# A change to a kernel

A Trainium2 kernel in raw Bass. Each change is traced through the code before it is run; then its result is given, and at the end why.

## The inputs

The reference program's inputs, by name, type and shape:

~~~text
x: float32 [4, 256, 256]
itok_BxS_13_99985: int32 [4, 256]
ctx_2048: float32 [4, 256, 256]
L0_attn_Wq1: float32 [256, 128]
L0_attn_Wq2: float32 [128, 512]
L0_attn_Wk1: float32 [256, 128]
L0_attn_Wk2: float32 [128, 512]
L0_attn_Wv: float32 [256, 512]
L0_attn_Wo: float32 [512, 256]
L0_attn_norm_w: float32 [512]
L0_ffn_weight: float32 [256, 256]
L0_ffn_bias: float32 [256]
L1_attn_w_project: float32 [768, 256]
L1_attn_w_out: float32 [256, 256]
L1_xattn_ln_w: float32 [256]
L1_xattn_ln_b: float32 [256]
L1_xattn_wq: float32 [2048, 256]
L1_xattn_wq_scale: float32 []
L1_xattn_q_in_scale: float32 [256]
L1_xattn_wqx: float32 [2048, 256]
L1_xattn_wqx_scale: float32 []
L1_xattn_qx_in_scale: float32 [256]
L1_xattn_wk: float32 [1024, 256]
L1_xattn_wk_scale: float32 []
L1_xattn_k_in_scale: float32 [256]
L1_xattn_wv: float32 [1024, 256]
L1_xattn_wv_scale: float32 []
L1_xattn_v_in_scale: float32 [256]
L1_xattn_w_kv_x: float32 [2048, 256]
L1_xattn_qln_w: float32 [128]
L1_xattn_qln_b: float32 [128]
L1_xattn_kln_w: float32 [128]
L1_xattn_kln_b: float32 [128]
L1_xattn_qxln_w: float32 [128]
L1_xattn_qxln_b: float32 [128]
L1_xattn_kxln_w: float32 [128]
L1_xattn_kxln_b: float32 [128]
L1_xattn_wproj: float32 [256, 4096]
L1_xattn_proj_w_scale: float32 []
L1_xattn_proj_in_scale: float32 []
L1_xattn_proj_smooth: float32 [4096]
L1_ffn_w_router: float32 [256, 128]
L1_ffn_w_gate: float32 [256, 1024]
L1_ffn_w_up: float32 [256, 1024]
L1_ffn_w_down: float32 [128, 256]
L1_ffn_amplitudes: float32 [128, 8, 2]
L1_ffn_expert_scale: float32 [128]
L1_ffn_shared_w_gate: float32 [256, 256]
L1_ffn_shared_w_up: float32 [256, 256]
L1_ffn_shared_w_down: float32 [256, 256]
~~~

## The kernel

This version passes the check below. Parts that the changes do not touch are left out, as marked.

~~~python
from contextlib import ExitStack
import numpy as np
import concourse.bass as bass
from concourse import mybir
F32 = mybir.dt.float32
F32R = mybir.dt.float32r
BF16 = mybir.dt.bfloat16
I32 = mybir.dt.int32
U16 = mybir.dt.uint16
U32 = mybir.dt.uint32
ALU = mybir.AluOpType
ACT = mybir.ActivationFunctionType
AX = mybir.AxisListType
P = 128
B, S, D = 4, 256, 256
# ... lines 16 to 21 left out
NH1, HD1 = 16, 16
G, HPG, HD = 8, 2, 128
# ... lines 24 to 33 left out
class Order:
    def __init__(self, eng, sem, base=0):
        self.eng, self.sem, self.base, self.n = eng, sem, base, 0
    def mark(self, ins):
        ins.then_inc(self.sem, 1)
        self.n += 1
    def wait(self):
        self.eng.wait_ge(self.sem, self.base + self.n)
    def link(self, ins):
        self.mark(ins)
        self.wait()
class Banks:
    def __init__(self, sem, name, first, count):
        self.first, self.count = first, count
        self.full = [sem(f"{name}_full{b}") for b in range(count)]
        self.drained = [sem(f"{name}_drained{b}") for b in range(count)]
    def bank(self, i):
        return self.first + i % self.count
    def claim(self, pe, i, base=0):
        before = base + i // self.count
        if not (isinstance(before, int) and before == 0):
            pe.wait_ge(self.drained[i % self.count], before)
        return self.bank(i)
    def filled(self, ins, i):
        ins.then_inc(self.full[i % self.count], 1)
    def wait_full(self, eng, i, base=0):
        eng.wait_ge(self.full[i % self.count], base + i // self.count + 1)
        return self.bank(i)
    def wait_drained(self, eng, i, base=0):
        eng.wait_ge(self.drained[i % self.count], base + i // self.count + 1)
    def drain(self, ins, i):
        ins.then_inc(self.drained[i % self.count], 1)
# ... lines 66 to 75 left out
        order.link(v.scalar_tensor_tensor(out=y2, in0=y2, scalar=-0.5, in1=val, op0=ALU.mult, op1=ALU.mult))
        order.link(v.scalar_tensor_tensor(out=out, in0=y2, scalar=1.5, in1=out, op0=ALU.add, op1=ALU.mult))
# ... lines 78 to 90 left out
        bank = banks.claim(pe, first + k)
# ... lines 92 to 96 left out
        bank = banks.wait_full(act, first + k)
# ... lines 98 to 102 left out
    def sem(self, name):
        s = self.held.enter_context(self.nc.semaphore(name, num=FIRST_SEM + len(self.own)))
        self.own.append(s.num)
        return s
# ... lines 107 to 113 left out
KINDS = ("q", "qx", "k", "v")
def round_steps(v, order, y, e, out):
    order.link(v.tensor_scalar(e.bitcast(U16), y.bitcast(U16), 0x7F80, None, ALU.bitwise_and))
    order.link(v.tensor_scalar(e, e, 2.0 ** -6, 24.0, ALU.max, ALU.mult))
    order.link(v.tensor_tensor(y, y, e, ALU.add))
    return v.tensor_tensor(out, y, e, ALU.subtract)
class Fills:
    def __init__(self, sem, banks):
# ... lines 122 to 134 stand in the diff
    def filled(self, ins, name):
        ins.then_inc(self.full[self.place[name][0]], 1)
    def wait_full(self, eng, name):
        bank, before = self.place[name]
        eng.wait_ge(self.full[bank], before + 1)
        return bank
    def drain(self, ins, name):
        ins.then_inc(self.drained[self.place[name][0]], 1)
    def wait_drained(self, eng, name):
        bank, before = self.place[name]
        eng.wait_ge(self.drained[bank], before + 1)
NF = E2 // P
NH = 2 * NE
NG, HG = 8, 4
# ... lines 149 to 155 stand in the diff
    def take(*names):
        nonlocal at
        for name in names:
            f.plan(ring[at % len(ring)], name)
            at += 1
# ... lines 161 to 182 left out
    ring, at = list(range(4)), 0
# ... lines 184 to 190 left out
    for n in range(NH + 1):
        if n == 4:
            take(("xT", "T", 0, 0), ("xT", "T", 0, 1), ("Yt", 0, 0), ("Yt", 0, 1))
        if n == 7:
# ... lines 195 to 221 stand in the diff
        plan_front(fills)
        both = range(2)
        x_loaded = [st.sem(f"x_loaded{h}") for h in both]
        w1_loaded, w2_loaded, wo_loaded = st.sem("w1_loaded"), st.sem("w2_loaded"), st.sem("wo_loaded")
        ctx_loaded, tern_loaded = st.sem("ctx_loaded"), st.sem("tern_loaded")
        proj_loaded, out_loaded = st.sem("proj_loaded"), st.sem("out_loaded")
        token_loaded, small_loaded, vec_loaded = st.sem("token_loaded"), st.sem("small_loaded"), st.sem("vec_loaded")
        bias_loaded, token_rows = st.sem("bias_loaded"), st.sem("token_rows")
        dve_order, pool_order = st.sem("dve_order"), st.sem("pool_order")
        ident_ready, ternary_ready, wo_ready = st.sem("ident_ready"), st.sem("ternary_ready"), st.sem("wo_ready")
        parity_ready = st.sem("parity_ready")
        moments, root = st.sem("moments"), st.sem("root")
        normed = [st.sem(f"normed{h}") for h in both]
        gated = [st.sem(f"gated{h}") for h in both]
        out_ready = [st.sem(f"out_ready{h}") for h in both]
# ... lines 237 to 243 stand in the diff
        xn, xT = c.xn, c.xT
        hid = [c.work[:, b:b + 2, :] for b in base]
        forget = [c.work[:, b + 2:b + 4, :] for b in base]
# ... lines 247 to 250 left out
        gate = [c.work[:, b + 12:b + 16, :] for b in base]
        square = [[c.work[:, n, :] for n in (b + 16, b + 17, 40, 41)] for b in base]
        hT = [c.work[:, b + 2:b + 6, :] for b in base]
# ... lines 254 to 264 stand in the diff
        raw = c.work[:, 18:27, :].rearrange("p s (r i) -> p s r i", r=2)
        raw_tern = c.work[:, 36, :].rearrange("p (r i) -> p r i", r=2)
        tern = c.work[:, 37:39, :].rearrange("p s (r i) -> p s r i", r=2)
# ... lines 268 to 278 left out
        def group(i):
            h, g = divmod(i, NG)
            s, rest = divmod(g, 4)
# ... lines 282 to 288 stand in the diff
                def whole(w):
                    return a[w].rearrange("(k p) n -> p k n", p=P)
# ... lines 291 to 312 left out
            def _(pe):
# ... lines 314 to 359 left out
                def recur_gates(h, f):
                    cols = slice(f * P, (f + 1) * P)
# ... lines 362 to 446 left out
                def score(i, pair):
                    h, s, j, e = group(i)
                    if i % NG == 0 and pair == 0:
# ... lines 450 to 479 stand in the diff
                        for y in range(2):
# ... lines 481 to 499 stand in the diff
                pe.wait_ge(ident_ready, 1)
                recur_in(0)
# ... lines 502 to 521 left out
                for what in "xqkv":
                    heads_in(0, what)
                for n in range(7, NH + 1):
                    expert(1, n)
# ... lines 526 to 539 stand in the diff
                        heads_out(0)
                    if i == QUANT_STEP:
                        turn_tokens("Q", 0, twice[0], normed_count("Q2"))
# ... lines 543 to 546 left out
            def _(act):
                def take_tokens(stage, h):
                    for k in range(KD):
                        name = ("xT", stage, h, k)
                        bank = fills.wait_full(act, name)
                        fills.drain(act.activation(xT[h][:, k, :], c.ps[:, bank, :], ACT.Copy), name)
                def take_square(name, dst):
                    bank = fills.wait_full(act, name)
                    fills.drain(act.activation(dst.rearrange("p k n -> p (k n)"), c.ps[:, bank, :], ACT.Copy), name)
# ... lines 556 to 575 left out
                def take_expert(h, n):
# ... lines 577 to 582 left out
                    fills.drain(ins, name)
                def take_queries(h):
                    act.wait_ge(parity_ready, 1)
                    for j in range(2):
                        name = ("q", h, j)
                        bank = fills.wait_full(act, name)
# ... lines 589 to 594 stand in the diff
                        name = ("v", h, y)
                        bank = fills.wait_full(act, name)
                        src = c.ps[:, bank, :].rearrange("p (b n) -> p b n", n=2 * HD1)
                        for e in range(2):
                            dst = v_tok[h][:, e, 2 * y:2 * y + 2, :].rearrange("p a n -> p (a n)").rearrange(
                                "p (b n) -> p b n", n=2 * HD1)
                            cols = slice(e * HD1, (e + 1) * HD1)
# ... lines 602 to 622 stand in the diff
                        bank = fills.wait_full(act, name)
                        w, b = VEC["ln_w"] + k, VEC["ln_b"] + k
                        fills.drain(act.activation(xT[h][:, k, :], c.ps[:, bank, :], ACT.Identity,
                                                   scale=c.vec[:, w:w + 1], bias=c.vec[:, b:b + 1]), name)
                    for k in range(KD):
                        fills.wait_drained(act, ("xT", "Q", h, k))
                def scale_kind(h, n):
                    m = len(KINDS) * h + n
                    if n >= 2:
                        act.wait_ge(split_kind, m - 1)
                    for k in range(KD):
                        col = VEC[KINDS[n]] + k
                        act.activation(y16[h][:, n % 2, k * HALF:(k + 1) * HALF], xT[h][:, k, :], ACT.Copy,
                                       scale=c.vec_inv[:, col:col + 1]).then_inc(scaled_kind, 1)
                for at, src, rows in vecs:
                    act.dma_start(c.vec_rows[at:at + rows, :], src.rearrange("(r p) -> r p", p=P)).then_inc(vec_loaded, 16)
# ... lines 639 to 665 left out
                take_tokens("T", 0)
                for n in range(4, 7):
# ... lines 668 to 693 stand in the diff
            @block.vector
            def _(v):
                order = Order(v, dve_order)
                def take_moments(stage, h, src):
                    for t in range(HT):
                        order.mark(v.bn_stats(c.half_stats[:, h, t, :], src[:, t, :]))
                    order.wait()
# ... lines 701 to 718 left out
                def add(kind, h, scale=None):
                    for t in range(HT):
# ... lines 721 to 723 left out
                        if scale is None:
                            ins = v.tensor_tensor(x[h][:, t, :], x[h][:, t, :], y, ALU.add)
                        else:
                            ins = v.scalar_tensor_tensor(out=x[h][:, t, :], in0=y, scalar=scale[:, t:t + 1], in1=x[h][:, t, :],
# ... lines 728 to 732 left out
                def ternary_weight():
# ... lines 734 to 741 left out
                    order.wait()
                    order.link(v.tensor_tensor(above, above, below, ALU.subtract))
                    order.link(v.tensor_tensor(above, above, w, ALU.subtract))
                    v.tensor_tensor(above, above, w, ALU.add).then_inc(ternary_ready, 1)
# ... lines 746 to 748 left out
                def masks():
                    for j in range(1, NE):
                        order.mark(v.tensor_scalar(c.mask[:, j, :], c.tok_col[:], float(j * (VOCAB // NE)), None, ALU.is_ge))
                    order.mark(v.tensor_scalar(c.mask[:, 0, :], c.tok_col[:], float(VOCAB // NE), None, ALU.is_lt))
                    order.wait()
                    for j in range(1, NE - 1):
# ... lines 755 to 763 stand in the diff
                    fills.drain(v.tensor_copy(c.tok_col[:], c.ps[:, bank, P:P + NT]), "vec")
                    fills.wait_drained(v, "vec")
                    order.wait()
# ... lines 767 to 784 left out
                def recur(h, f):
# ... lines 786 to 789 left out
                    for s in range(2):
                        cols = slice(s * S, (s + 1) * S)
# ... lines 792 to 795 left out
                    fills.drain(v.tensor_tensor(gate[h][:, f, :], gate[h][:, f, :], c.ps[:, bank, :], ALU.mult), ("Q", h, f))
# ... lines 797 to 816 left out
                def choose(h, e):
                    for t in range(HT):
                        name = ("acc", h, e, t // 2)
                        bank = fills.wait_full(v, name)
                        ins = v.scalar_tensor_tensor(out=x[h][:, t, :], in0=c.ps[:, bank, t % 2 * D:t % 2 * D + D],
                                                     scalar=c.mask[:, e, HT * h + t:HT * h + t + 1], in1=x[h][:, t, :],
                                                     op0=ALU.mult, op1=ALU.add)
                        if t % 2:
                            fills.drain(ins, name)
                    for y in range(2):
                        fills.wait_drained(v, ("acc", h, e, y))
# ... lines 828 to 861 stand in the diff
                    v.wait_ge(scaled_kind, KD * m + KD)
                    order.link(v.tensor_scalar(y, y, FP8_MAX, -FP8_MAX, ALU.min, ALU.max))
                    if n >= 2:
                        v.wait_ge(split_kind, m - 1)
                    order.link(v.tensor_scalar(e.bitcast(U16), y.bitcast(U16), 0x7F80, None, ALU.bitwise_and))
                    order.link(v.tensor_scalar(e, e, 2.0 ** -6, 24.0, ALU.max, ALU.mult))
                    v.tensor_tensor(y, y, e, ALU.add).then_inc(rounded, 1)
# ... lines 869 to 909 left out
                normalise("C", 0, x[0], xn[0], normed[0])
                choose(1, 1)
# ... lines 912 to 950 stand in the diff
                for n in range(len(KINDS)):
                    quantise(1, n)
            @block.gpsimd
            def _(pool):
                order = Order(pool, pool_order)
# ... lines 956 to 961 stand in the diff
                def constants():
# ... lines 963 to 968 stand in the diff
                    pool.tensor_copy(c.causal16[:], c.causal[:])
                    order.link(pool.iota(c.iota_i[:], pattern=[[1, EXP]], base=0, channel_multiplier=0))
# ... lines 971 to 976 left out
                def root_of(stage, h):
                    i = roots.index((stage, h))
                    pool.wait_ge(moments, HT * (i + 1))
                    order.link(pool.tensor_scalar(c.spread[:, h, :], c.half_mv[:, h, :, 1], LN_EPS, 1.0, ALU.add, ALU.mult))
                    pool.tensor_tensor(c.half_rstd[:, h, :], c.spread[:, h, :], c.minus_half[:, 0:HT], ALU.pow).then_inc(root, 1)
# ... lines 982 to 985 left out
                def add_bias(h):
                    pool.wait_ge(bias_loaded, 16)
                    pool.wait_ge(normed[h], normed_count("T"))
                    pool.tensor_tensor(x[h], x[h], c.bias[:].unsqueeze(1).broadcast_to([P, HT, D]), ALU.add).then_inc(biased, 1)
# ... lines 990 to 1003 stand in the diff
                    y, e = y16[h][:, n % 2, :], e16[h][:, n % 2, :]
                    pool.tensor_tensor(c.xq[:, n, :, h, :], y.rearrange("p (k n) -> p k n", k=KD),
                                       e.rearrange("p (k n) -> p k n", k=KD), ALU.subtract).then_inc(split_kind, 1)
# ... lines 1007 to 1011 left out
                rms(0)
# ... lines 1013 to 1018 stand in the diff
                root_of("C", 0)
                root_of("T", 1)
# ... lines 1021 to 1036 stand in the diff
                    split(1, n)
WEIGHTS, PROBS_T, HEADS_T, OUT, ADD, SCORES = 0, 2, 6, 9, 11, 12
SLOT_FILLS, RING = 16, 4
# ... lines 1040 to 1046 left out
class SlotRing(Banks):
    def before(self, n, j):
        fills = [(m, i) for m in range(n + 1) for i in range(j % RING, SLOT_FILLS, RING) if present(m, i)]
        return fills.index((n, j))
    def claim(self, pe, j, n):
        before = self.before(n, j)
        if not (isinstance(before, int) and before == 0):
            pe.wait_ge(self.drained[j % RING], before)
        return self.bank(j)
    def wait_full(self, eng, j, n):
        eng.wait_ge(self.full[j % RING], self.before(n, j) + 1)
        return self.bank(j)
    def wait_drained(self, eng, j, n):
        eng.wait_ge(self.drained[j % RING], self.before(n, j) + 1)
# ... lines 1061 to 1070 left out
        self.weights = self.n < ITEMS - B
# ... lines 1072 to 1082 left out
W_COLS = {0: (0, 256), 1: (256, 256), 2: (512, 128), 3: (640, 128)}
CENTRED = (0, 1, 2, 4)
def group_attention_stage(nc, c, a):
    with Stage(nc) as st:
        proj = Banks(st.sem, "proj", 0, 4)
        ring = SlotRing(st.sem, "ring", 4, RING)
        first = Banks(st.sem, "first", 4, RING)
# ... lines 1090 to 1105 left out
        with nc.Block() as block:
# ... lines 1107 to 1129 left out
            def _(pe):
                def weights(banks, j, base, w):
                    bank = banks.claim(pe, j, base)
                    if w < 6:
                        rows = ([0, 1], [2, 3], [4], [5], [6], [7])[w]
# ... lines 1135 to 1153 left out
                def project(t, o):
                    b, par = o.s, group_parity(o.g)
                    bank = proj.claim(pe, 2 * t, o.n)
                    def product(bank, at, kind):
                        col, width = W_COLS[kind]
# ... lines 1159 to 1173 left out
                def turn_probs(o):
                    for side in range(2):
                        pe.wait_ge(probs_ready, 2 * o.n + (side - 3))
                        for kt in range(2):
                            j = PROBS_T + 2 * side + kt
                            bank = ring.claim(pe, j, o.n)
                            for i in range(4):
                                last = pe.transpose(c.ps[:, bank, i * P:(i + 1) * P],
                                                    c.probs[:, side, i // 2, i % 2, kt * P:(kt + 1) * P], c.ident[:])
                            ring.filled(last, j)
# ... lines 1184 to 1193 left out
                def average(o):
                    pe.wait_ge(proj_read, 4 * o.n - 4)
                    for side in range(2):
                        bank = ring.claim(pe, OUT + side, o.n)
                        for kt in range(2):
                            j = PROBS_T + 2 * side + kt
                            if j % RING != (OUT + side) % RING:
                                ring.wait_drained(pe, j, o.n)
                            last = pe.matmul(c.ps[:, bank, :], c.values[:, o.seq_of_average, kt, side, :], c.probsT[:, 2 * side + kt, :],
                                             start=kt == 0, stop=kt == 1)
                        ring.filled(last, OUT + side)
# ... lines 1205 to 1248 left out
            def _(act):
                def weights(banks, j, base, w, g):
                    bank = banks.wait_full(act, j, base)
                    par = group_parity(g)
                    if w < 4:
                        col, width = W_COLS[w]
# ... lines 1255 to 1268 left out
                def take_projection(t, o):
                    for i in range(2):
                        bank = proj.wait_full(act, 2 * t + i, o.n)
                        for h in range(3):
                            act.activation(c.squares[:, t, 3 * i + h, :], c.ps[:, bank, h * HD:(h + 1) * HD], ACT.Square,
                                           accum_out=c.head_sum[:, t, 3 * i + h:3 * i + h + 1])
                        act.activation(c.values[:, o.s, t, i, :], c.ps[:, bank, 3 * HD:4 * HD], ACT.Copy).then_inc(proj_read, 1)
                def take_probs(o):
                    for i in (0, 2):
                        bank = ring.wait_full(act, PROBS_T + i, o.n)
                        ring.drain(act.activation(c.probsT[:, i, :], c.ps[:, bank, :], ACT.Copy), PROBS_T + i)
# ... lines 1280 to 1356 left out
                def take_probs(o):
                    for i in (1, 3):
                        bank = ring.wait_full(v, PROBS_T + i, o.n)
                        ring.drain(v.tensor_copy(c.probsT[:, i, :], c.ps[:, bank, :]), PROBS_T + i)
# ... lines 1361 to 1368 left out
                def quantise(o):
                    for side in range(2):
                        ring.wait_drained(v, OUT + side, o.n - 1)
                    order.link(v.tensor_scalar(c.cat_y, c.cat_y, FP8_MAX, -FP8_MAX, ALU.min, ALU.max))
                    round_steps(v, order, c.cat_y, c.cat_e, c.cat[:].rearrange("p i n -> p (i n)")).then_inc(cat_ready, 1)
                def row_max(o, side):
                    for h in range(HPG):
                        j = SCORES + 2 * side + h
                        bank = ring.wait_full(v, j, o.n)
                        i = 4 * side + 2 * h
                        v.tensor_reduce(c.score_bias[:, i:i + 2], c.ps[:, bank, :].rearrange("p (t n) -> p t n", n=S),
                                        AX.X, ALU.max, negate=True).then_inc(biased, 1)
# ... lines 1381 to 1410 left out
            def _(pool):
                order = Order(pool, pool_order)
                def head_scale(o):
                    pool.wait_ge(proj_read, 4 * o.n + 4)
                    rstd = c.head_rstd[:].rearrange("p t h -> p (t h)")
                    total = c.head_sum[:].rearrange("p t h -> p (t h)")
# ... lines 1417 to 1422 left out
def mixed_experts_stage(nc, c, half):
    X_T, ROUTE, SHARED, COEF_T, COEF, Y, MIXED_T = 0, 2, 3, 11, 12, 25, 27
    BASIS = (7, 13, 17, 21)
    with Stage(nc) as st:
        banks = Banks(st.sem, "bank", 0, 8)
# ... lines 1428 to 1430 left out
        xn, xT = c.xn, c.xT
# ... lines 1432 to 1440 left out
        with nc.Block() as block:
# ... lines 1442 to 1506 left out
            def _(act):
# ... lines 1508 to 1511 left out
                for t in range(HT):
                    act.activation(exps[:, t, :], logits[:, t, :], ACT.Exp, bias=c.neg_best[:, t:t + 1],
                                   accum_out=c.exp_sum[:, t:t + 1])
# ... lines 1515 to 1531 left out
            def _(v):
# ... lines 1533 to 1566 left out
                for t in range(HT):
# ... lines 1568 to 1580 left out
                    for k in range(1, NB):
                        ins = v.scalar_tensor_tensor(out=mixed[:, t, :], in0=flat[:, k, :], scalar=c.coef_nb[:, t, k:k + 1],
# ... lines 1583 to 1590 left out
def build(nc, a, out):
    c, kept = Core(), ExitStack()
    with kept:
        held = kept
        def sb(name, *shape, dt=F32):
            return held.enter_context(nc.sbuf_tensor(name, list(shape), dt))
        c.ps = kept.enter_context(nc.psum_tensor("ps", [P, 8, 512], F32))
        c.ident = sb("ident", P, P)
# ... lines 1599 to 1627 left out
            c.xT = sb("xT" + which, P, KD, HALF)
        with ExitStack() as held:
# ... lines 1630 to 1642 left out
            c.causal = sb("causal", P, P)
# ... lines 1644 to 1652 stand in the diff
            c.w_q2 = sb("w_q2", P, E2)
# ... lines 1654 to 1661 left out
            c.work = sb("work", P, 42, 512)
# ... lines 1663 to 1685 left out
                c.heads = sb("heads", P, 2, 2, 6, HD)
                c.values = sb("values", P, B, 2, 2, HD)
                c.qT = sb("qT", P, 2, HPG, S)
                c.kT = sb("kT", P, 2, S)
                c.probs = sb("probs", P, 2, HPG, 2, S)
# ... lines 1691 to 1701 left out
                c.best = sb("best", P, HT, 8)
# ... lines 1703 to 1742 left out
~~~

## The check

Each version is built for the chip and then run in the instruction-level simulator with its race detector on. The run must end, and the outputs must be finite and agree with the reference within bounds. A version can fail by a data race, a semaphore race, a deadlock, NaN or inf, wrong values, a read of memory that it has not written, or a refusal by the build. The simulator fills memory that was never written with NaN and refuses most reads of bytes that still belong to an earlier tile.

## Change 1, to the kernel above

~~~diff
--- before.py
+++ after.py
@@ -122,13 +122,24 @@
         self.full = [sem(f"full{b}") for b in range(banks)]
         self.drained = [sem(f"drained{b}") for b in range(banks)]
         self.place, self.had = {}, [0] * banks
+        self.beside, self.owed = {}, [None] * banks
     def plan(self, bank, name):
         self.place[name] = (bank, self.had[bank])
+        self.beside[name] = self.owed[bank]
+        self.owed[bank] = None
         self.had[bank] += 1
+    def plan_pair(self, bank, name):
+        self.place[name] = (bank, self.had[bank])
+        self.beside[name] = (bank + 1, self.had[bank + 1])
+        self.had[bank] += 1
+        self.owed[bank + 1] = (bank, self.had[bank])
     def claim(self, pe, name):
         bank, before = self.place[name]
         if before:
             pe.wait_ge(self.drained[bank], before)
+        if self.beside[name]:
+            other, count = self.beside[name]
+            pe.wait_ge(self.drained[other], count)
         return bank
     def bank(self, name):
         return self.place[name][0]
@@ -149,7 +160,7 @@
 STEPS = 2 * NG
 LN_STAGES = ("R", "H", "T", "C", "Q1", "Q2")
 C_SPLIT = {2: "x", 3: "q", 4: "k", 5: "v"}
-OUT_STEP, QUANT_STEP = 10, 13
+OUT_STEP, QUANT_STEP = 9, 12
 SQUARE = ("q", "k", "v", "out")
 def plan_front(f):
     ring, at = list(range(8)), 0
@@ -195,27 +206,40 @@
             take(("xT", "C", 0, 0), ("xT", "C", 0, 1))
             take(*[("q", 0, j) for j in range(2)], *[("k", 0, j) for j in range(2)], *[("v", 0, j) for j in range(2)])
         expert(1, n)
-    ring, at = list(range(4)), 0
-    take(*[("S", 0, n) for n in range(HG)])
-    for n, name in enumerate((("xT", "T", 1, 0), ("xT", "T", 1, 1), ("Yt", 1, 0), ("Yt", 1, 1))):
-        f.plan(4 + n, name)
-    for i in range(STEPS + 3):
+    at = 0
+    def next_pair():
+        nonlocal at
+        at += 1
+        return (0, 2, 4)[(at - 1) % 3]
+    def inserted(*names):
+        bank = next_pair()
+        for n, name in enumerate(names):
+            f.plan(bank + n, name)
+    for pair in range(2):
+        f.plan_pair(next_pair(), ("S", 0, pair))
+    inserted(("xT", "T", 1, 0), ("xT", "T", 1, 1))
+    inserted(("Yt", 1, 0), ("Yt", 1, 1))
+    f.plan(6, ("T", 0))
+    for i in range(STEPS + 2):
         if i + 1 < STEPS:
-            take(*[("S", i + 1, n) for n in range(HG)])
-        if 0 <= i - 1 < STEPS:
-            for m in range(3):
-                f.plan(4 + m, ("P", i - 1, m))
-        if 0 <= i - 2 < STEPS and i % 2 == 0:
-            f.plan(7, ("O", (i - 2) // 2))
+            for pair in range(2):
+                f.plan_pair(next_pair(), ("S", i + 1, pair))
+        if i < STEPS:
+            for pair in range(2):
+                f.plan_pair(next_pair(), ("ST", i, pair))
+        if 0 <= i - 1 < STEPS and i % 2:
+            f.plan(7, ("O", (i - 1) // 2))
+        if i + 1 < STEPS:
+            f.plan(6, ("T", i + 1))
         for h in range(2):
             if h == 1 and i in C_SPLIT:
                 what = C_SPLIT[i]
-                take(*[("xT", "C", 1, k) if what == "x" else (what, 1, k) for k in range(2)])
+                inserted(*[("xT", "C", 1, k) if what == "x" else (what, 1, k) for k in range(2)])
             if i == OUT_STEP + NG * h:
-                take(("Yc", h, 0), ("Yc", h, 1))
+                inserted(("Yc", h, 0), ("Yc", h, 1))
             if h == 0 and i == QUANT_STEP:
-                take(("xT", "Q", 0, 0), ("xT", "Q", 0, 1))
-    take(("xT", "Q", 1, 0), ("xT", "Q", 1, 1))
+                inserted(("xT", "Q", 0, 0), ("xT", "Q", 0, 1))
+    inserted(("xT", "Q", 1, 0), ("xT", "Q", 1, 1))
 def front_stage(nc, c, a):
     with Stage(nc) as st:
         fills = Fills(st.sem, 8)
@@ -237,7 +261,7 @@
         squared, rms_root = st.sem("squared"), st.sem("rms_root")
         opened, hidden_ready, used = st.sem("opened"), st.sem("hidden_ready"), st.sem("used")
         biased, v_zeroed = st.sem("biased"), st.sem("v_zeroed")
-        lowered, inverted, scaled = st.sem("lowered"), st.sem("inverted"), st.sem("scaled")
+        averaged, cleared = st.sem("averaged"), st.sem("cleared")
         scaled_kind, rounded, split_kind = st.sem("scaled_kind"), st.sem("rounded"), st.sem("split_kind")
         base = (0, 18)
         x = [c.x_all[:, h] for h in both]
@@ -254,11 +278,12 @@
         opening = [c.work[:, b + 6:b + 8, :] for b in base]
         gate2 = [c.work[:, b + 8:b + 10, :] for b in base]
         qT = [c.work[:, b:b + 4, :] for b in base]
-        kT = [c.work[:, b + 4:b + 6, :] for b in base]
+        kT = [c.work[:, b + 12:b + 16, :] for b in base]
         v_tok = [c.work[:, b + 6:b + 10, :].rearrange("p (e a) (b n) -> p e (a b) n", e=2, b=2) for b in base]
         oT = [c.work[:, b + 10:b + 12, :] for b in base]
-        probs = [c.work[:, s:s + 3, :].rearrange("p a n -> p (a n)").rearrange("p (h n) -> p h n", h=HG) for s in (36, 39, 12)]
-        pT = [c.work[:, s:s + 3, :] for s in (30, 33)]
+        pT = [c.work[:, s:s + 3, :].rearrange("p a n -> p (a n)").rearrange("p (h n) -> p h n", h=HG) for s in (36, 39)]
+        lifted = [c.work[:, 16, e * S:(e + 1) * S] for e in range(2)]
+        best = [c.work[:, 17, e * S:(e + 1) * S].rearrange("p (t n) -> p t n", t=2) for e in range(2)]
         y16 = [c.work[:, b:b + 2, :].bitcast(BF16) for b in base]
         e16 = [c.work[:, b + 2:b + 4, :].bitcast(BF16) for b in base]
         twice = [c.work[:, b + 4:b + 6, :].rearrange("p a (b n) -> p (a b) n", b=2) for b in base]
@@ -282,7 +307,8 @@
             return h, s, rest // 2, rest % 2
         def normed_count(stage):
             return HT * (("R", "H", "T", "C", "Q2").index(stage) + 1)
-        T_COLS = (slice(0, P), slice(P, P + S))
+        S_COLS = (slice(0, P), slice(P, P + S))
+        T_COLS = (slice(0, S), slice(S, S + P))
         with nc.Block() as block:
             @block.sync
             def _(sp):
@@ -450,30 +476,42 @@
                         for n in range(2):
                             fills.wait_drained(pe, ("q", h, n))
                             fills.wait_drained(pe, ("k", h, n))
-                    heads = (2 * pair, 2 * pair + 1)
-                    banks = [fills.claim(pe, ("S", i, n)) for n in heads]
+                    name = ("S", i, pair)
+                    first = fills.claim(pe, name)
                     for t in range(2):
-                        for n, bank in zip(heads, banks):
-                            rows = slice(32 * n, 32 * n + 32)
-                            pe.matmul(c.ps[:, bank, T_COLS[t]], qT[h][rows, 2 * j + e, s * S + t * P:s * S + (t + 1) * P],
-                                      kT[h][rows, j, s * S:s * S + (t + 1) * P], start=t == 0, stop=False, skip_group_check=True)
-                    for n, bank in zip(heads, banks):
-                        pe.matmul(c.ps[:, bank, 0:P], c.ident16[:], c.causal16[:], start=False, stop=True, skip_group_check=True)
-                        last = pe.matmul(c.ps[:, bank, 2 * P:3 * P], c.ident16[:], c.causal16[:], start=False, stop=True,
-                                         skip_group_check=True)
-                        fills.filled(last, ("S", i, n))
-                def turn_probs(i):
-                    ring = probs[i % 3]
-                    for m in range(3):
-                        pe.wait_ge(scaled, 4 * i + (2 * m + 2 if m < 2 else 4))
-                        bank = fills.claim(pe, ("P", i, m))
-                        for n in range(4):
-                            if m < 2:
-                                head, cols = 2 * m + n // 2, slice(n % 2 * P, n % 2 * P + P)
-                            else:
-                                head, cols = n, slice(2 * P, 3 * P)
-                            last = pe.transpose(c.ps[:, bank, n * P:(n + 1) * P], ring[:, head, cols], c.ident[:])
-                        fills.filled(last, ("P", i, m))
+                        for n in range(2):
+                            rows = slice(64 * pair + 32 * n, 64 * pair + 32 * n + 32)
+                            pe.matmul(c.ps[:, first + n, S_COLS[t]], qT[h][rows, 2 * j + e, s * S + t * P:s * S + (t + 1) * P],
+                                      kT[h][rows, 2 * j + e, s * S:s * S + (t + 1) * P], start=t == 0, stop=False,
+                                      skip_group_check=True)
+                    for n in range(2):
+                        for at in (0, 2 * P):
+                            last = pe.matmul(c.ps[:, first + n, at:at + P], c.ident16[:], c.causal16[:], start=False, stop=True,
+                                             skip_group_check=True)
+                    fills.filled(last, name)
+                def turn_best(i):
+                    for pair in range(2):
+                        fills.wait_drained(pe, ("S", i, pair))
+                    name = ("T", i)
+                    bank = fills.claim(pe, name)
+                    for t in range(2):
+                        last = pe.transpose(c.ps[:, bank, t * P:(t + 1) * P], best[i % 2][:, t, :], c.ident[:])
+                    fills.filled(last, name)
+                def score_turned(i, pair):
+                    h, s, j, e = group(i)
+                    fills.wait_drained(pe, ("T", i))
+                    name = ("ST", i, pair)
+                    first = fills.claim(pe, name)
+                    for t in range(2):
+                        for n in range(2):
+                            rows = slice(64 * pair + 32 * n, 64 * pair + 32 * n + 32)
+                            pe.matmul(c.ps[:, first + n, T_COLS[t]], kT[h][rows, 2 * j + e, s * S + t * P:s * S + (t + 1) * P],
+                                      lifted[i % 2][rows, t * P:S], start=t == 0, stop=False, skip_group_check=True)
+                    for n in range(2):
+                        for at in (0, S):
+                            last = pe.matmul(c.ps[:, first + n, at:at + P], c.causal16[:], c.ident16[:], start=False, stop=True,
+                                             skip_group_check=True)
+                    fills.filled(last, name)
                 def average(i):
                     h, s, j, e = group(i)
                     if i % NG == 0:
@@ -481,19 +519,20 @@
                             fills.wait_drained(pe, ("v", h, y))
                     name = ("O", i // 2)
                     bank = fills.claim(pe, name) if e == 0 else fills.bank(name)
-                    for m in range(3):
-                        fills.wait_drained(pe, ("P", i, m))
-                    turned_ = pT[i % 2]
-                    for n in range(HG):
-                        cols = slice(j * P + 32 * n, j * P + 32 * n + 32)
-                        pe.matmul(c.ps[32 * n:32 * n + 32, bank, 0:S], v_tok[h][:, e, 2 * s, cols],
-                                  turned_[:, n // 2, n % 2 * S:(n % 2 + 1) * S], start=e == 0, stop=False, skip_group_check=True)
-                    for n in range(HG):
-                        cols = slice(j * P + 32 * n, j * P + 32 * n + 32)
-                        last = pe.matmul(c.ps[32 * n:32 * n + 32, bank, P:S], v_tok[h][:, e, 2 * s + 1, cols],
-                                         turned_[:, 2, n * P:(n + 1) * P], start=False, stop=e == 1, skip_group_check=True)
+                    for pair in range(2):
+                        fills.wait_drained(pe, ("ST", i, pair))
+                    for t in range(2):
+                        for total in range(2):
+                            for n in range(HG):
+                                cols = slice(j * P + 32 * n, j * P + 32 * n + 32)
+                                weights = c.ones32[:, e, :] if total else v_tok[h][:, e, 2 * s + t, cols]
+                                last = pe.matmul(c.ps[32 * n:32 * n + 32, bank, total * S + t * P:(total + 1) * S], weights,
+                                                 pT[i % 2][:, n, T_COLS[t]], start=e == 0 and t == 0 and total == 0,
+                                                 stop=e == 1 and t == 1, skip_group_check=True)
                     if e == 1:
                         fills.filled(last, name)
+                    else:
+                        last.then_inc(averaged, 1)
                 def heads_out(h):
                     fills.wait_drained(pe, ("O", 4 * h + 3))
                     project("Yc", h, oT[h], c.w_outT)
@@ -526,14 +565,18 @@
                 score(0, 0)
                 score(0, 1)
                 ternary(1)
-                for i in range(STEPS + 3):
+                turn_best(0)
+                for i in range(STEPS + 2):
                     if i + 1 < STEPS:
                         score(i + 1, 0)
                         score(i + 1, 1)
+                    if i < STEPS:
+                        score_turned(i, 0)
+                        score_turned(i, 1)
                     if 0 <= i - 1 < STEPS:
-                        turn_probs(i - 1)
-                    if 0 <= i - 2 < STEPS:
-                        average(i - 2)
+                        average(i - 1)
+                    if i + 1 < STEPS:
+                        turn_best(i + 1)
                     if i in C_SPLIT:
                         heads_in(1, C_SPLIT[i])
                     if i == OUT_STEP:
@@ -589,6 +632,14 @@
                         for e in range(2):
                             last = act.activation(qT[h][:, 2 * j + e, :], c.ps[:, bank, :], ACT.Copy, scale=c.parity[:, e:e + 1])
                         fills.drain(last, name)
+                def take_keys(h):
+                    for j in range(2):
+                        name = ("k", h, j)
+                        bank = fills.wait_full(act, name)
+                        for e in range(2):
+                            last = act.activation(kT[h][:, 2 * j + e, :], c.ps[:, bank, :], ACT.Identity,
+                                                  scale=c.own_rows[:, e:e + 1], bias=c.one_row[:, 1 - e:2 - e])
+                        fills.drain(last, name)
                 def take_values(h):
                     act.wait_ge(v_zeroed, h + 1)
                     for y in range(2):
@@ -602,21 +653,15 @@
                             last = act.activation(dst[:, :, cols], src[:, :, cols], ACT.Copy)
                         fills.drain(last, name)
                 def exps(i, pair):
-                    act.wait_ge(lowered, 4 * i + 2 * pair + 2)
-                    if i >= 3 and pair == 0:
-                        fills.wait_full(act, ("P", i - 3, 2))
-                    for n in (2 * pair, 2 * pair + 1):
-                        bank = fills.bank(("S", i, n))
-                        for t in range(2):
-                            at = 4 * pair + 2 * t + n % 2
-                            last = act.activation(probs[i % 3][:, n, T_COLS[t]], c.ps[:, bank, T_COLS[t]], ACT.Exp,
-                                                  bias=c.neg_max[:, i % 3, at:at + 1],
-                                                  accum_out=c.row_sum[:, i % 3, at:at + 1])
-                        fills.drain(last, ("S", i, n))
-                def take_probs(i):
-                    name = ("P", i, 0)
-                    bank = fills.wait_full(act, name)
-                    fills.drain(act.activation(pT[i % 2][:, 0, :], c.ps[:, bank, :], ACT.Copy), name)
+                    first = fills.wait_full(act, ("ST", i, pair))
+                    if i >= 2 and pair == 0:
+                        if i % 2:
+                            fills.wait_full(act, ("O", (i - 2) // 2))
+                        else:
+                            act.wait_ge(averaged, (i - 2) // 2 + 1)
+                    for n in range(2):
+                        last = act.activation(pT[i % 2][:, 2 * pair + n, :], c.ps[:, first + n, 0:S + P], ACT.Exp)
+                    fills.drain(last, ("ST", i, pair))
                 def take_affine(h):
                     for k in range(KD):
                         name = ("xT", "Q", h, k)
@@ -668,26 +713,27 @@
                     take_expert(1, n)
                 take_tokens("C", 0)
                 take_queries(0)
+                take_keys(0)
                 take_values(0)
                 take_expert(1, 7)
                 take_tokens("T", 1)
-                for i in range(STEPS + 3):
+                for i in range(STEPS + 2):
                     if i < STEPS:
                         exps(i, 0)
                         exps(i, 1)
-                    what = C_SPLIT.get(i - 1)
+                    what = C_SPLIT.get(i)
                     if what == "x":
                         take_tokens("C", 1)
                     if what == "q":
                         take_queries(1)
+                    if what == "k":
+                        take_keys(1)
                     if what == "v":
                         take_values(1)
-                    if i == QUANT_STEP + 1:
+                    if i == QUANT_STEP:
                         take_affine(0)
-                    if 0 <= i - QUANT_STEP - 2 < len(KINDS):
-                        scale_kind(0, i - QUANT_STEP - 2)
-                    if 0 <= i - 1 < STEPS:
-                        take_probs(i - 1)
+                    if 0 <= i - QUANT_STEP - 1 < len(KINDS):
+                        scale_kind(0, i - QUANT_STEP - 1)
                 take_affine(1)
                 for n in range(len(KINDS)):
                     scale_kind(1, n)
@@ -755,9 +801,12 @@
                         order.link(v.tensor_tensor(c.mask[:, j, :], c.mask[:, j, :], c.mask[:, j + 1, :], ALU.subtract))
                 def parity():
                     v.wait_ge(ident_ready, 1)
-                    order.link(v.tensor_reduce(c.parity[:], c.ident[:].rearrange("p (i e n) -> p e i n", e=2, n=HD1),
+                    order.link(v.tensor_reduce(c.own_rows[:], c.ident[:].rearrange("p (i e n) -> p e i n", e=2, n=HD1),
                                                AX.XY, ALU.add))
-                    v.tensor_scalar(c.parity[:], c.parity[:], 1.0 / float(np.sqrt(HD1)), None, ALU.mult).then_inc(parity_ready, 1)
+                    order.mark(v.tensor_reduce(c.one_row[:], c.ident[:].rearrange("p (i e n) -> p e i n", e=2, n=HD1)[:, :, :, 0],
+                                               AX.X, ALU.add))
+                    order.wait()
+                    v.tensor_scalar(c.parity[:], c.own_rows[:], 1.0 / float(np.sqrt(HD1)), None, ALU.mult).then_inc(parity_ready, 1)
                 def constants():
                     bank = fills.wait_full(v, "vec")
                     order.mark(v.tensor_copy(c.vec[:], c.ps[:, bank, 0:NVEC]))
@@ -828,34 +877,34 @@
                 def ternary_tail(h):
                     v.wait_ge(biased, h + 1)
                     add("Yt", h)
-                def take_keys(h):
-                    for j in range(2):
-                        name = ("k", h, j)
-                        bank = fills.wait_full(v, name)
-                        fills.drain(v.tensor_copy(kT[h][:, j, :], c.ps[:, bank, :]), name)
                 def row_max(i, pair):
-                    first = fills.wait_full(v, ("S", i, 2 * pair))
-                    fills.wait_full(v, ("S", i, 2 * pair + 1))
+                    h, s, j, e = group(i)
+                    name = ("S", i, pair)
+                    first = fills.wait_full(v, name)
+                    if pair == 0:
+                        if i < 2:
+                            v.wait_ge(cleared, 1)
+                        else:
+                            fills.wait_full(v, ("T", i - 2))
+                    at = 64 * pair + HD1 * (1 - e)
                     for t in range(2):
-                        at = 4 * pair + 2 * t
-                        v.tensor_reduce(c.neg_max[:, i % 3, at:at + 2], c.ps[:, first:first + 2, T_COLS[t]], AX.X, ALU.max,
-                                        negate=True).then_inc(lowered, 1)
-                def invert(i, pair):
-                    fills.wait_drained(v, ("S", i, 2 * pair + 1))
-                    if i >= 3:
-                        v.wait_ge(scaled, 4 * (i - 3) + 4)
-                    v.reciprocal(c.row_inv[:, i % 3, 4 * pair:4 * pair + 4],
-                                 c.row_sum[:, i % 3, 4 * pair:4 * pair + 4]).then_inc(inverted, 1)
-                def take_probs(i):
-                    for m in (1, 2):
-                        name = ("P", i, m)
-                        bank = fills.wait_full(v, name)
-                        fills.drain(v.tensor_copy(pT[i % 2][:, m, :], c.ps[:, bank, :]), name)
+                        last = v.tensor_reduce(best[i % 2][:, t, at:at + 33:32], c.ps[:, first:first + 2, S_COLS[t]], AX.X, ALU.max,
+                                               negate=True)
+                    fills.drain(last, name)
+                def lift(i):
+                    h, s, j, e = group(i)
+                    name = ("T", i)
+                    bank = fills.wait_full(v, name)
+                    if i >= 2:
+                        fills.wait_full(v, ("ST", i - 2, 1))
+                    fills.drain(v.tensor_tensor(lifted[i % 2], qT[h][:, 2 * j + e, s * S:(s + 1) * S], c.ps[:, bank, 0:S], ALU.add),
+                                name)
                 def take_heads(i):
                     h, s, j, e = group(i)
                     name = ("O", i // 2)
                     bank = fills.wait_full(v, name)
-                    fills.drain(v.tensor_copy(oT[h][:, j, s * S:(s + 1) * S], c.ps[:, bank, 0:S]), name)
+                    order.link(v.reciprocal(c.row_inv[:], c.ps[:, bank, S:2 * S]))
+                    fills.drain(v.tensor_tensor(oT[h][:, j, s * S:(s + 1) * S], c.ps[:, bank, 0:S], c.row_inv[:], ALU.mult), name)
                 def quantise(h, n):
                     m = len(KINDS) * h + n
                     y, e = y16[h][:, n % 2, :], e16[h][:, n % 2, :]
@@ -912,39 +961,31 @@
                 expert(1, 5)
                 expert(1, 6)
                 choose(1, 2)
-                take_keys(0)
                 expert(1, 7)
                 choose(1, 3)
                 layernorm_x("T", 1)
                 row_max(0, 0)
                 row_max(0, 1)
                 ternary_tail(1)
+                lift(0)
                 layernorm_x("C", 1)
-                for i in range(STEPS + 3):
-                    if i < STEPS:
-                        invert(i, 0)
+                for i in range(STEPS + 2):
                     if i + 1 < STEPS:
                         row_max(i + 1, 0)
-                    if i < STEPS:
-                        invert(i, 1)
-                    if C_SPLIT.get(i - 1) == "k":
-                        take_keys(1)
-                    if i == OUT_STEP + 1:
+                        row_max(i + 1, 1)
+                        lift(i + 1)
+                    if 0 <= i - 1 < STEPS and i % 2 == 0:
+                        take_heads(i - 1)
+                    if i == OUT_STEP:
                         add("Yc", 0)
-                    if i + 1 < STEPS:
-                        row_max(i + 1, 1)
-                    if 0 <= i - 1 < STEPS:
-                        take_probs(i - 1)
-                    if 0 <= i - 2 < STEPS and i % 2:
-                        take_heads(i - 2)
-                    if i == 6:
+                    if i == 7:
                         mixing()
                     if i == OUT_STEP + 1:
                         layernorm("Q1", 0, x[0], xn[0], None)
                     if i == OUT_STEP + 2:
                         layernorm("Q2", 0, xn[0], twice[0], normed[0])
-                    if 0 <= i - QUANT_STEP - 2 < len(KINDS):
-                        quantise(0, i - QUANT_STEP - 2)
+                    if 0 <= i - QUANT_STEP - 1 < len(KINDS):
+                        quantise(0, i - QUANT_STEP - 1)
                 add("Yc", 1)
                 layernorm("Q1", 1, x[1], xn[1], None)
                 layernorm("Q2", 1, xn[1], twice[1], normed[1])
@@ -956,6 +997,7 @@
                 def prepare():
                     order.link(pool.memset(c.ident[:], 0.0))
                     pool.memset(c.ones[:], 1.0)
+                    order.mark(pool.memset(c.ones32[:], 0.0))
                     order.mark(pool.memset(c.minus_half[:], -0.5))
                     pool.affine_select(out=c.ident[:], in_=c.ident[:], compare_op=ALU.not_equal, fill=1.0, base=0,
                                        pattern=[[-1, P]], channel_multiplier=1).then_inc(ident_ready, 1)
@@ -963,6 +1005,9 @@
                     pool.wait_ge(ident_ready, 1)
                     pool.tensor_scalar(c.centre[:], c.ident[:], -1.0 / HD, 1.0, ALU.add, ALU.mult)
                     pool.tensor_copy(c.ident16[:], c.ident[:])
+                    order.wait()
+                    for e in range(2):
+                        pool.memset(c.ones32[:, e, HD1 * e:HD1 * (e + 1)], 1.0)
                     order.link(pool.memset(c.causal[:], 0.0))
                     order.link(pool.affine_select(out=c.causal[:], in_=c.causal[:], compare_op=ALU.is_ge,
                                                   fill=-1.0e9, base=0, pattern=[[-1, P]], channel_multiplier=1))
@@ -990,14 +1035,8 @@
                 def zero_values(h):
                     pool.wait_ge(hidden_ready, NH * h + NH)
                     pool.memset(v_tok[h].rearrange("p e a n -> p (e a n)"), 0.0).then_inc(v_zeroed, 1)
-                def scale_probs(i, pair):
-                    pool.wait_ge(inverted, 2 * i + pair + 1)
-                    for t in range(2):
-                        at = 4 * pair + 2 * t
-                        p = probs[i % 3][:, 2 * pair:2 * pair + 2, T_COLS[t]]
-                        width = P * (t + 1)
-                        inv = c.row_inv[:, i % 3, at:at + 2].unsqueeze(2).broadcast_to([P, 2, width])
-                        pool.tensor_tensor(p, p, inv, ALU.mult).then_inc(scaled, 1)
+                def clear_best():
+                    pool.memset(c.work[:, 17, :], 0.0).then_inc(cleared, 1)
                 def split(h, n):
                     m = len(KINDS) * h + n
                     pool.wait_ge(rounded, m + 1)
@@ -1013,6 +1052,7 @@
                 root_of("H", 0)
                 rms(1)
                 root_of("H", 1)
+                clear_best()
                 root_of("T", 0)
                 add_bias(0)
                 zero_values(0)
@@ -1021,16 +1061,10 @@
                 add_bias(1)
                 zero_values(1)
                 root_of("C", 1)
-                for i in range(STEPS + 3):
-                    if i < STEPS:
-                        scale_probs(i, 0)
-                        scale_probs(i, 1)
-                    if i == OUT_STEP + 1:
-                        root_of("Q1", 0)
-                    if i == OUT_STEP + 2:
-                        root_of("Q2", 0)
-                    if 0 <= i - QUANT_STEP - 2 < len(KINDS):
-                        split(0, i - QUANT_STEP - 2)
+                root_of("Q1", 0)
+                root_of("Q2", 0)
+                for n in range(len(KINDS)):
+                    split(0, n)
                 root_of("Q1", 1)
                 root_of("Q2", 1)
                 for n in range(len(KINDS)):
@@ -1644,9 +1678,10 @@
             c.causal16 = sb("causal16", P, P, dt=BF16)
             c.ident16 = sb("ident16", P, P, dt=BF16)
             c.parity = sb("parity", P, 2)
-            c.neg_max = sb("neg_max", P, 3, 8)
-            c.row_sum = sb("row_sum", P, 3, 8)
-            c.row_inv = sb("row_inv", P, 3, 8)
+            c.own_rows = sb("own_rows", P, 2)
+            c.one_row = sb("one_row", P, 2)
+            c.ones32 = sb("ones32", P, 2, 32)
+            c.row_inv = sb("row_inv", P, S)
             c.bias = sb("bias", P, D)
             c.w_q1 = sb("w_q1", P, KD, HID)
             c.w_k1 = sb("w_k1", P, KD, HID)
~~~

### Trace

1. Hunks in order.
- `Fills` gains `plan_pair`, `beside`, `owed`: one count covers two adjacent banks.
- `OUT_STEP`, `QUANT_STEP` become 9, 12.
- The plan uses pairs 0/2/4 for `S`, `ST` and insertions, bank 6 for `T`, bank 7 for `O`.
- Semaphores `averaged`, `cleared` replace `lowered`, `inverted`, `scaled`.
- `kT` moves to slots 12-15/30-33; `pT` to 36-38/39-41; `lifted` is slot 16, `best` slot 17.
- PE: pair scores, `turn_best`, `score_turned`, `average` with totals.
- ACT: `take_keys`, `exps` from `ST`.
- DVE: `own_rows`, `one_row`, `row_max`, `lift`, `take_heads` with a reciprocal.
- Pool: `ones32`, `clear_best`; probability scaling removed.
- Small buffers exchanged: 288 bytes per partition go, 1296 come. The space total cannot be formed from the printed lines.

2. Pair accounting. `plan_pair(0, S0p0)` stores `beside=(1, had[1])`, raises `had[0]` and sets `owed[1]=(0, had[0])`. The later `inserted(Yt)` in banks 0,1 makes the bank-1 fill take `owed[1]`, so it waits for the pair's drain. The following pair `ST0p0` on 0 waits `drained[0]` and, by `beside`, `drained[1]`. For pair after pair, `drained[bank]` is signalled only after both banks are read: in `row_max` by the second reduction over `first:first+2`, in `exps` by the activation of n=1. Both engines are strict FIFO, so the last one finishing covers the earlier one. Bank+1 is therefore never refilled early.

3. Does PE claim in plan order? The plan is S0p0:0, S0p1:2, xT T1:4, Yt1:0, T0:6. PE issues `score(0,0)`, `score(0,1)`, `ternary(1)`, `turn_best(0)`; the body of `ternary` is left out, but the order of its names fits. Trip i plans S(i+1), ST(i), O, T(i+1), insertion; PE runs score, `score_turned(i)`, `average(i-1)`, `turn_best(i+1)`, then insertions. O is planned at odd i, when `average(i-1)` has e=0 and claims it. The orders match.

4. Deadlock, first trips. i=0: S1p0 on 2 needs S0p1 drained; S1p1 on 4 needs ACT's `take_tokens("T", 1)`; ST0p0 on 0 needs Yt1 drained by `ternary_tail(1)`, which precedes `lift(0)` on DVE; ST0p1 on 2 needs S1p0, drained by `row_max(1,0)`. `lift(1)` waits T1, which PE issues after ST0. i=1: S2 uses 4 and 0, the latter needing `exps(0,0)`; ST1 uses 2 and 4, needing `exps(0,1)` and `row_max(2,0)`. `row_max(2,0)` only needs T0 full. No wait points forward to work behind the waiter.

5. Middle trip with an insertion, i=4, "k". The insertion lands on the bank of S(5)p1 and needs that drained by DVE. ACT takes it in the same step after `exps(4,1)`, as `C_SPLIT.get(i)` now says; ST(5)p0 is the next user and needs only that. At i=9, `heads_out(0)` needs O3, read by `take_heads(7)` at DVE step 8; `add("Yc", 0)` comes after `lift(10)`, whose T10 PE issues before `heads_out`. The bank's next user is ST(10)p0 in step 10. At i=12, `turn_tokens("Q", ...)` needs the Q2 layernorm of DVE step 11, and Pool's `root_of("Q1", 0)` is no longer behind anything in the loop.

6. Last trips. `scale_kind(0, n)` and `quantise(0, n)` both run at steps 13-16, inside the 18 trips; n=2 at step 15 needs one `split`, which follows `rounded` from step 13. `take_heads(15)` is at i=16 and `average(15)` too. The plan puts Yc 1 at i=17 and Q 1 after, as the tail needs.

7. Values: `own_rows[p,e]` is 1 in half e of each 32 rows, `one_row[p,e]` is 1 where p%32 = 16e. `take_keys` with `bias=c.one_row[:, 1 - e:2 - e]` puts 1 in row 16(1-e), where `qT` of parity e is zero, so S is unharmed. `row_max` writes the negated maximum at `64 * pair + HD1 * (1 - e)` and 32 further (largest column 112). The transpose places it on that same row, and `lifted` = qT plus it. ST is therefore score minus maximum. e = i%2, so each half of slot 17 always uses the same columns and `clear_best` keeps the rest zero.

8. Mask and flags. ST t=0 writes 0:256, t=1 writes 256:384 for queries 128:256. `causal16` as stationary against `ident16` gives the transposed mask at 0 and 256, both diagonal blocks. Start is set only on the first matmul of each bank; t=1 finds clear bits and overwrites, as the Trainium skill's PSUM page describes. The two row tiles write different banks. The exponent reads columns 0:384, all written.

9. Could the second region in `average` lose its sum? Start occurs once per n, at e=0, t=0, total=0, in the quadrant 32n; the total at 256:512 begins on clear bits, then accumulates through t and e. `ones32[:, e, :]` has ones in columns 16e..16e+15, so every row gets its own head's positive total before `reciprocal`; 512 fp32 fill one bank exactly. No division by zero follows. `take_heads` has one PSUM input per instruction.

10. Reuse. `lifted` is rewritten after ST(i-2,1) is full. `best` is rewritten after T(i-2) is full. `pT`: odd i waits O((i-2)//2), even i waits `averaged` ≥ (i-2)//2+1; i=2 gives 1 from `average(0)`, i=4 gives 2 from `average(2)`. `row_inv` is linked to its reader; the next O fill waits for the preceding drain, so the next reciprocal is ordered too. The removed `scaled` waits protected only `probs` and the former row buffers, which no longer exist.

11. Slots. `square[0]` owns 16,17 and 40,41; `clear_best` follows `root_of("H", 1)`, which waits the moments of both halves' H stage. The names in the left-out lines 247-250 cannot be checked. `kT` replaces `gate` and is written only after the k projection, late in PE order. `twice[0]` at 4-5 no longer meets `kT`. `y16[0]` at step 13 is past the last `qT[0]` reads (`lift(7)`).

12. Is `ones32` ordered? The zero memset is marked and `order.wait()` precedes the ones. The ones carry no increment, but each Q7 core runs its instructions in turn, so the later signalled Pool operations (`cleared`, `root`) cover them, and PE reaches `average` through S drains that follow `cleared`. `own_rows` and `one_row` both complete before `parity_ready`, which `take_queries` awaits ahead of `take_keys`.

13. The riskiest access is the refill of the odd bank of a pair, closed by `pe.wait_ge(self.drained[other], count)`; next is slot 17, closed by `v.wait_ge(cleared, 1)`. No fault was found; residual risk sits in left-out users of slots 12-17 and in the space total. The forecast is a pass.

Verdict before the run: it passes the check (chance of passing: 80 in 100).

### Result

The version passed the check. It also gave the right result on a Trainium2 chip.

## Why change 1 passed

A near version deadlocked:

~~~text
DeadlockException: Deadlock detected!
simulate(): machine quiescent with 52 timeline(s) still parked — deadlock:
  core 0 I-1971: parked on SemWait { wait: SyncWait { sync_type: semaphore, id: 132, ant_name: Some("full4"), wait_mode: sem_ge_imm, wait_value: Some(14), wait_reg: None }, receive_overhead_ns: 4 }
  core 0 I-2588: parked on SemWait { wait: SyncWait { sync_type: semaphore, id: 134, ant_name: Some("full6"), wait_mode: sem_ge_imm, wait_value: Some(12), wait_reg: None }, receive_overhead_ns: 11 }
[cut]
~~~

From that version to this one:

~~~diff
--- before.py
+++ after.py
@@ -129,10 +129,7 @@
         self.owed[bank] = None
         self.had[bank] += 1
-        if bank % 2:
-            self.owed[bank - 1] = (bank, self.had[bank])
     def plan_pair(self, bank, name):
         self.place[name] = (bank, self.had[bank])
-        self.beside[name] = self.owed[bank]
-        self.owed[bank] = None
+        self.beside[name] = (bank + 1, self.had[bank + 1])
         self.had[bank] += 1
         self.owed[bank + 1] = (bank, self.had[bank])
~~~

The place that could most easily have broken is the meeting of banks 6 and 7 in `Fills`. At odd i the plan puts `O` on bank 7, then `("T", i + 1)` on bank 6. `O` is claimed by the average with e == 0, and `fills.filled(last, name)` comes only with e == 1, one trip later. `T` must therefore never wait for `O`'s drain.

In this version only `self.owed[bank + 1] = (bank, self.had[bank])` sets `owed`, for pairs at 0, 2 and 4, so `owed[6]` stays None and `T` claims bank 6 on its own drains. Pairs guard their odd bank with `self.beside[name] = (bank + 1, self.had[bank + 1])`.

The near version also ran `self.owed[bank - 1] = (bank, self.had[bank])` for every odd bank. Planning O 0 then made T 2 wait for bank 7's drain. In trip 1 PE would stop in `turn_best(2)`, ahead of the `average(1)` that fills O 0: it waits on itself.

The message fits. Likely the wait on `full6` is `lift(2)` for T 2, and the wait on `full4` is `exps(2, 0)` for ST 2, whose pair falls on bank 4. Those are the third and fifth fills of their banks in this part, so 12 and 14 both leave nine earlier ones. PE's own entry is cut. The rule comes from the code.

The trace in hindsight. The forecast was right. Steps 3 and 4 decided it: PE claims in plan order, and the first trips contain no cycle. Neither asked whether a plain fill inherits a wait from its neighbour; that `T` on bank 6 owes nothing to `O` on bank 7 was left untested, and that is where the near version stopped.

Step 4 is false in "only needs T0 full": `row_max(2, 0)` first does `fills.wait_full(v, name)` on its own `S` pair. The conclusion stands, since PE issues that pair ahead of ST 1. In step 5, "needs only that" holds for the bank of ST(5)p0 alone: `score_turned` first waits for T 5's drain as well, which PE's earlier `turn_best(5)` and DVE's `lift(5)` supply.

The other numbers recount correctly. Steps 3 and 11 leaned on left-out lines, as they said; the pass settles the space total and slots 12-17 for the simulator, and the chip run gave the right result.

To carry over. When a bank planner makes one fill wait for a neighbouring bank's drain, check every bank that passes through it, single fills included: a fill must not wait for the drain of one that the same engine completes only later in its queue.
